# A change to a kernel

A Trainium2 kernel in raw Bass. Each change is traced through the code before it is run; then its result is given, and at the end why.

## The inputs

The reference program's inputs, by name, type and shape:

~~~text
x: float32 [16, 256, 128]
ctx_768: float32 [16, 64, 96]
L0_attn_Wq: float32 [128, 128]
L0_attn_bq: float32 [128]
L0_attn_Wk: float32 [128, 128]
L0_attn_bk: float32 [128]
L0_attn_Wv: float32 [128, 128]
L0_attn_bv: float32 [128]
L0_attn_Wo: float32 [128, 128]
L0_attn_bo: float32 [128]
L0_xattn_Wq: float32 [128, 128]
L0_xattn_bq: float32 [128]
L0_xattn_Wk: float32 [96, 128]
L0_xattn_bk: float32 [128]
L0_xattn_Wv: float32 [96, 128]
L0_xattn_bv: float32 [128]
L0_xattn_W1: float32 [128, 256]
L0_xattn_b1: float32 [256]
L0_xattn_W2: float32 [256, 128]
L0_xattn_b2: float32 [128]
L0_ffn_router_w: float32 [16, 128]
L0_ffn_gate_up_w: float32 [16, 128, 256]
L0_ffn_down_w: float32 [16, 128, 128]
L0_ffn_shared_gate_w: float32 [256, 128]
L0_ffn_shared_up_w: float32 [256, 128]
L0_ffn_shared_down_w: float32 [128, 256]
~~~

## The kernel

This version passes the check below. Parts that the changes do not touch are left out, as marked.

~~~python
import numpy as np
import concourse.bass as bass
from concourse import mybir
from contextlib import ExitStack
F32 = mybir.dt.float32
BF16 = mybir.dt.bfloat16
I32 = mybir.dt.int32
U32 = mybir.dt.uint32
ACT = mybir.ActivationFunctionType
ALU = mybir.AluOpType
AX = mybir.AxisListType
B, S, E = 16, 256, 128
M, EC = 64, 96
H, D = 16, 8
BLOCK, NGLOB = 64, 8
NB = S // BLOCK
PAIRS = H // 2
NT = B * S // 128
NE, TOPK, ED, SD = 16, 2, 128, 256
CAP = B * S + 128
# ... lines 21 to 27 stand in the diff
RUNS = [(GLOBALS[0], 1, 1, 0), (GLOBALS[1], GLOBALS[3] - GLOBALS[1], 4, 1), (GLOBALS[2], GLOBALS[4] - GLOBALS[2], 3, 5)]
G_ORDER = [a + s * i for a, s, c, _ in RUNS for i in range(c)]
assert sorted(G_ORDER) == GLOBALS
Q_PART = (0, 0, 0, 1, 1, 2)
K_PART = (0, 1, 2, 0, 1, 0)
NP = len(Q_PART)
# ... lines 34 to 36 left out
def constant_columns():
    p = np.arange(128)
    c = {}
    c["ident"] = np.eye(128)
# ... lines 41 to 51 left out
    c["experts"] = np.concatenate([np.tile(e, (128, 1)), np.tile(e * CAP, (128, 1)), p[:, None]], axis=1)
    c["ahead"] = np.concatenate([(p[:, None] < p[None, :]), np.ones((128, 128))], axis=1)
    return c
def shape_constants():
    p, t, k = np.arange(128)[:, None, None], np.arange(NT)[None, :, None], np.arange(TOPK)[None, None, :]
    row_of = ((t * 128 + p) * TOPK + k).reshape(128, NT * TOPK)
    return {"constants": np.concatenate(list(constant_columns().values()), axis=1).astype(np.float32),
            "row_of": np.concatenate([row_of, ROWS + 128 * np.arange(2 * NE)[None, :] + np.arange(128)[:, None]], axis=1).astype(np.int32)}
def at_least(eng, sem, value):
    if not isinstance(value, int) or value > 0:
        eng.wait_ge(sem, value)
def decoder(nc, t, out, phases="ABC"):
    ctx = ExitStack()
    with ctx:
        def sb(name, shape, dt=F32):
            return ctx.enter_context(nc.sbuf_tensor(name, shape, dt))
# ... lines 68 to 78 left out
        e_ = Sems("expert_")
        h_ = Sems("shared_")
        g_ = Sems("gather_")
        X = sb("x_rows", [128, NT, E])
        constants = sb("constants", list(t["constants"].shape))
        held, at = {}, 0
# ... lines 85 to 87 left out
        ident, same_head, outside, head_of_row = (held[n] for n in ("ident", "same_head", "outside", "head_of_row"))
# ... lines 89 to 106 left out
        wgu = sb("wgu", [E, NE, 2 * ED])
# ... lines 108 to 148 left out
        wd = kbd[0][:, :, :, :, :].rearrange("p j n a k -> p (j n a k)").bitcast(F32).rearrange("p (e c) -> p e c", c=E)
        zero_rows = sb("zero_rows", [128, 2 * NE - 1 + SLOT])
        row_of = sb("row_of", list(t["row_of"].shape), I32)
        st3, mv3 = sb("st3", [128, 2, 6]), sb("mv3", [128, 2, 2])
        veps3, rstd3 = sb("veps3", [128, 2]), sb("rstd3", [128, 2])
        xn3 = [sb(f"xn3_{i}", [128, 2, TOPK, SLOT]) for i in range(2)]
# ... lines 155 to 158 left out
        topf = sb("topf", [128, 2, TOPK])
        onehot = sb("onehot", [128, NT, TOPK, NE])
        topv = sb("topv", [128, NT, TOPK])
# ... lines 162 to 164 left out
        slots = sb("slots", [128, 2 * TOPK])
        picked = sb("picked", [128, 2, TOPK, NE])
        sloti = [sb(f"sloti{i}", [128, 2 * TOPK], I32) for i in range(2)]
        used = [sb(f"used{i}", [128, NE]) for i in range(2)]
        plan = sb("plan", [128, 6, NE])
        plani = sb("plani", [128, 2, NE], I32)
        tile_of = sb("tile_of", [128, 4])
        tails = sb("tails", [1, NE], I32)
# ... lines 173 to 194 stand in the diff
        ys = nc.dram_tensor("expert_out", (ROWS + 2 * NE * 128, E), F32, kind="Internal").ap()
        def loop2(eng, body, n):
            for k in (0, 1):
                body(k, 0, k)
            with eng.Fori(1, n // 2 - 1) as i:
                for k in (0, 1):
                    body(2 * i + k, i, k)
            for k in (0, 1):
# ... lines 203 to 226 stand in the diff
            with eng.Fori(alone // 2, B // 2 - 1) as i:
                body(2 * i, 0, True, True)
                body(2 * i + 1, 1, True, True)
            body(B - 2, 0, True, False)
            body(B - 1, 1, False, False)
        def numbers(eng, where, most):
            return nc.values_load_multi_w_load_instructions(where, engines=[eng.engine], min_val=0, max_val=most,
                                                            skip_runtime_bounds_check_because="the plan keeps them in range")[1]
        CROSS = "B" in phases
        def routed(b):
            return "C" in phases and (not isinstance(b, int) or 0 <= b < B)
        def wait_apart(eng, *waits):
            held = [(sem, v if isinstance(v, int) else eng.to_reg(v)) for sem, v in waits]
            eng.wait_ge(w_("began"), 1)
            for sem, v in held:
                at_least(eng, sem, v)
# ... lines 243 to 245 left out
        def _(sp):
            def load(dst, src, sem="weights", **how):
                sp.dma_start(dst, src, **how).then_inc(w_(sem), 16)
# ... lines 249 to 277 left out
            def regroup(s, b, p, keys):
                at = 0 if keys else S * p
                at_least(sp, s("pair"), 4 * (b - 1))
                for k in range(3):
                    sp.wait_ge(s("part"), 3 * b + k + 1)
                    for i in range(NP):
                        if Q_PART[i] == k:
                            sp.dma_start(qs[p][16 * i:16 * i + 16, :, :], part[:, k, at:at + S]).then_inc(s("got"), 16)
                        if keys and K_PART[i] == k:
                            sp.dma_start(kbd[p][16 * i:16 * i + 16].rearrange("r j n a k -> r j (n a k)"),
                                         part[:, k, S:3 * S]).then_inc(s("got"), 16)
                    if k == 0 and not keys:
                        sp.dma_start(ckbd[p][0:KROWS, :, :, :].rearrange("r j a k -> r j (a k)"),
                                     ck_scr[:, :, :, bass.ds(2 * M * b, 2 * M)].rearrange("i r j n -> (i r) j n")).then_inc(s("got"), 16)
                        at_least(sp, s("od"), b - 1)
                        sp.dma_start(cvbd[p][:, :, :], cvbd_all[:, bass.ds(b, 1), :, :].squeeze(1)).then_inc(s("got"), 16)
                wait_apart(sp, (s("got"), GOT[keys] * b + GOT[keys]))
            regroup(s_, 0, 0, True)
            sp.wait_ge(w_("ckpart"), 3)
            for i, k in enumerate(K_PART):
                sp.dma_start(ck_scr[i].rearrange("r j n -> (r j) n"), ckpart[:, k].rearrange("p b a k -> p (b a k)")).then_inc(w_("ck_put"), 16)
            sp.wait_ge(w_("ck_put"), 16 * NP)
            load(wgu[:, :, :], t["L0_ffn_gate_up_w"].rearrange("e c h -> c e h"), "experts")
            loop(sp, lambda b, p, one, two: one and regroup(s_, b + 1, 1 - p, True))
            if "B" in phases:
                sp.wait_ge(w_("cv"), 8)
                regroup(c_, 0, 0, False)
                sp.wait_ge(w_("set"), 5)
                for e in range(NE):
                    sp.dma_start(xs[NE * CAP + 128 * e:NE * CAP + 128 * (e + 1), :], zero_rows[:, NE + e:NE + e + SLOT]).then_inc(e_("zeros"), 16)
                sp.wait_ge(s_("pair"), 4 * B)
                load(wd, t["L0_ffn_down_w"].rearrange("e c h -> c e h"), "experts")
                loop(sp, lambda b, p, one, two: one and regroup(c_, b + 1, 1 - p, False))
            ov = out.rearrange("b (u p) c -> p (b u) c", p=128)
            if "C" not in phases:
                sp.wait_ge((c_ if "B" in phases else s_)("x_new"), B)
                sp.dma_start(ov, X[:, :, :]).then_inc(w_("stored"), 16)
                sp.wait_ge(w_("stored"), 16)
                return
            sp.wait_ge(r_("tails"), 1)
            with sp.Fori(0, NE // 4) as i:
                for q, end in enumerate(numbers(sp, tails[0:1, bass.ds(4 * i, 4)], NE * CAP - 128)):
                    sp.dma_start(xs[bass.ds(end, 128), :], zero_rows[:, bass.ds(4 * i + q, SLOT)]).then_inc(e_("zeros"), 16)
# ... lines 321 to 343 stand in the diff
        def _(pool):
            g = nc.gpsimd
            def rstd_of(s, b, mv=mv, veps=veps, rstd=rstd):
                wait_apart(pool, (s("aggr"), 2 * b + 2), (s("norm"), 2 * b))
                g.tensor_scalar(veps[:, :], mv[:, :, 1], EPS, None, ALU.add).then_inc(s("veps"), 1)
                pool.wait_ge(s("veps"), b + 1)
# ... lines 350 to 359 left out
            g.tensor_copy(identb[:, :], ident).then_inc(w_("ordered"), 1)
            g.memset(cvbd_all[:, :, :, :], 0.0).then_inc(w_("zeroed"), 1)
            g.memset(ck32, 0.0).then_inc(w_("zeroed"), 1)
            def add_bias(s, b, bias):
                pool.wait_ge(s("norm"), 2 * b + 2)
                g.tensor_tensor(X[:, bass.ds(2 * b, 2), :], X[:, bass.ds(2 * b, 2), :],
                                bias.unsqueeze(1).to_broadcast([128, 2, E]), ALU.add).then_inc(s("x_biased"), 1)
            def self_start(b, p):
                wait_apart(pool, (s_("xnT"), b + 1), (s_("vtok_ps"), b))
                for first, step, n, to in RUNS:
                    last = g.tensor_copy(xg[:, :, to:to + n],
                                         xnT[:, first:first + step * (n - 1) + 1:step].unsqueeze(1).to_broadcast([128, H, n]))
                last.then_inc(s_("xg"), 1)
                pool.wait_ge(s_("qk32"), 4 * b + 4)
                for dst, of in ((kg, k32), (qg, qkz)):
                    for first, step, n, to in RUNS:
                        src = of[p][:, first:first + step * (n - 1) + 1:step]
                        last = g.tensor_tensor(dst[p][:, :, to:to + n], src.unsqueeze(1).to_broadcast([128, H, n]),
                                               head_of_row[:, :].unsqueeze(2).to_broadcast([128, H, n]), ALU.mult)
                    last.then_inc(s_("kgqg"), 1)
            def self_body(b, p, one, two):
# ... lines 381 to 389 left out
                g.tensor_tensor(v, v, outside[:, :].unsqueeze(2).to_broadcast([128, NB, BLOCK]), ALU.mult).then_inc(s_("gmasked"), 1)
                wait_apart(pool, (s_("gq_rcp"), b + 1))
                g.tensor_scalar(pgq[:, :], pgq[:, :], gstat[:, 3:4], None, ALU.mult).then_inc(s_("gq_norm"), 1)
# ... lines 393 to 405 left out
            g.tensor_copy(zero_rows[:, E:E + 2 * NE].bitcast(I32), row_of[:, NT * TOPK:]).then_inc(w_("set"), 1)
# ... lines 407 to 413 left out
            if "B" in phases:
                def route_slots(b, p):
# ... lines 416 to 420 left out
                    for u in range(2):
                        g.tensor_tensor(picked[:, u, :, :], onehot[:, bass.ds(2 * b + u, 1), :, :].squeeze(1),
                                        rowpos[:, u, :].unsqueeze(1).to_broadcast([128, TOPK, NE]), ALU.mult).then_inc(r_("picked"), 1)
# ... lines 424 to 432 left out
                    g.tensor_copy(xn3[p][:, :, :, E:E + 1].rearrange("p u k o -> p (u k) o").bitcast(I32),
                                  row_of[:, bass.ds(4 * b, 4)].unsqueeze(2)).then_inc(r_("named"), 1)
                    g.tensor_copy(sloti[p][:, :], slots[:, :]).then_inc(r_("slot"), 1)
                def scatter(b, p):
                    wait_apart(pool, (r_("slot"), b + 1), (r_("named"), b + 1), (r_("twin"), b + 1), (r_("sent"), 64 * b))
                    for u in range(2):
                        for k in range(TOPK):
                            pool.indirect_dma_start(xs, bass.IndirectOffsetOnAxis(sloti[p][:, 2 * u + k:2 * u + k + 1], 0),
# ... lines 441 to 447 left out
                def cross_body(b, p, one, two):
                    add_bias(c_, b, rows[:, 1, :])
                    if two:
                        rstd_of(c_, b + 2)
                    route(b, p)
                loop(pool, cross_body, 4)
# ... lines 454 to 464 stand in the diff
            def context_biases():
                dve.wait_ge(w_("setup_ps"), 2)
                v.tensor_tensor(bo_[:, :], MISC[:, 0:E], rows[:, 0, :], ALU.add).then_inc(w_("bo_"), 1)
                v.tensor_tensor(cb1_[:, :], MISC[:, E:E + 2], cols[:, 6:8], ALU.add).then_inc(w_("bo_"), 1)
            def context_parts():
                dve.wait_ge(w_("ck32"), 4)
# ... lines 471 to 477 left out
            def stats(s, b, arrived, st=st, mv=mv):
                arrived(b)
                for u in range(2):
                    v.bn_stats(st[:, u, :], X[:, bass.ds(2 * b + u, 1), :].squeeze(1)).then_inc(s("stats"), 1)
# ... lines 482 to 484 left out
            def normalise(s, b):
                dve.wait_ge(s("rstd"), b + 1)
                at_least(dve, s("xT_ps"), b)
                for u in range(2):
                    v.tensor_scalar(xn[:, u, :], X[:, bass.ds(2 * b + u, 1), :].squeeze(1), mv[:, u, 0:1], rstd[:, u:u + 1],
                                    ALU.subtract, ALU.mult).then_inc(s("norm"), 1)
            def split_rest(s, b, p, n, at=0):
                r = res[:, 0:n]
                dve.wait_ge(s("part"), 3 * b + 1)
                v.tensor_tensor(r, qkz[p][:, 0:n], part[:, 0, at:at + n], ALU.subtract).then_inc(s("res"), 1)
                dve.wait_ge(s("res"), b + 1)
                v.tensor_copy(part[:, 1, at:at + n], r).then_inc(s("part"), 1)
                dve.wait_ge(s("part"), 3 * b + 2)
                v.tensor_tensor(part[:, 2, at:at + n], r, part[:, 1, at:at + n], ALU.subtract).then_inc(s("part"), 1)
            def row_max(s, b, u, half):
                use = 4 * b + 2 * u + half
                dve.wait_ge(s("scores"), use + 1)
                bank = P1[half]
                v.tensor_reduce(nmax[:, u, 8 * half:8 * half + 8], bank[:, :].rearrange("p (h k) -> p h k", k=64),
# ... lines 504 to 515 left out
            def attended(s, b):
# ... lines 517 to 519 left out
                v.tensor_tensor(attT[:, :], OD[:, 0:S], rden[:, :], ALU.mult).then_inc(s("attT"), 1)
# ... lines 521 to 525 left out
            def self_vg(b, p):
                dve.wait_ge(s_("vtok_ps"), b + 1)
                v.tensor_tensor(vg[p][:, :], A1[:, 2 * E:3 * E], same_head[:, :], ALU.mult).then_inc(s_("vg"), 1)
# ... lines 529 to 535 left out
            def self_body(b, p, one, two):
# ... lines 537 to 551 left out
                v.tensor_scalar(gstat[:, 1:2], gstat[:, 0:1], SCALE, None, ALU.mult).then_inc(s_("gq_bias"), 1)
# ... lines 553 to 569 left out
                elif CROSS:
                    dve.wait_ge(s_("xT_ps"), B)
# ... lines 572 to 574 left out
                v.tensor_tensor(gtmp[:, :, :], MISC[:, 0:128].rearrange("p (h g) -> p h g", g=NGLOB),
                                same_head[:, ::D].unsqueeze(2).to_broadcast([128, H, NGLOB]), ALU.mult).then_inc(s_("gtmp"), 1)
# ... lines 577 to 604 left out
            if "B" in phases:
                def cross_end(b):
                    dve.wait_ge(c_("y_ps"), b + 1)
# ... lines 608 to 611 left out
                def route_normalise(b, p):
# ... lines 613 to 616 left out
                    for u in range(2):
                        v.tensor_scalar(xn3[p][:, u, 0, 0:E], X[:, bass.ds(2 * b + u, 1), :].squeeze(1), mv3[:, u, 0:1],
                                        rstd3[:, u:u + 1], ALU.subtract, ALU.mult).then_inc(r_("norm"), 1)
                def route_pick(b):
# ... lines 621 to 628 left out
                    v.tensor_copy(topf[:, :, :], topi[:, :, 0:TOPK]).then_inc(r_("topf"), 1)
                    dve.wait_ge(r_("topf"), b + 1)
                    for u in range(2):
                        v.tensor_tensor(onehot[:, bass.ds(2 * b + u, 1), :, :].squeeze(1), number.unsqueeze(1).to_broadcast([128, TOPK, NE]),
                                        topf[:, u, :].unsqueeze(2).to_broadcast([128, TOPK, NE]), ALU.is_equal).then_inc(r_("onehot"), 1)
                    dve.wait_ge(r_("onehot"), 2 * b + 2)
                    oh = onehot[:, bass.ds(2 * b, 2), :, :]
# ... lines 636 to 643 left out
                def cross_body(b, p, one, two):
# ... lines 645 to 653 left out
                    if not isinstance(b, int) or b > 0:
# ... lines 655 to 667 left out
            if "C" in phases:
                def shared_gated(u, c, bank):
                    dve.wait_ge(h_("silu"), 2 * u + c + 1)
                    at_least(dve, h_("y_ps"), u)
                    v.tensor_tensor(shs[:, c, :], bank[:, :], sgs[:, c, :], ALU.mult).then_inc(h_("h"), 1)
                def shared_end(u, bank):
# ... lines 674 to 688 stand in the diff
                    step[0] += 1
                    ins.then_inc(r_("plan"), 1)
                    dve.wait_ge(r_("plan"), step[0])
                end = used[0]
                dve.wait_ge(r_("slot"), B)
                v.tensor_copy(tails[0:1, :], end[0:1, :]).then_inc(r_("tails"), 1)
# ... lines 695 to 699 left out
                then(v.tensor_tensor_scan(plan[:, CUM, :], plan[:, ONE, :], plan[:, TL, :], 0.0, ALU.mult, ALU.add))
                then(v.tensor_scalar(plan[:, MET, :], plan[:, CUM, :], experts[:, 2 * NE:2 * NE + 1], None, ALU.is_le))
                then(v.tensor_tensor(plan[:, AHEAD, :], plan[:, MET, :], plan[:, TL, :], ALU.mult))
                then(v.tensor_reduce(tile_of[:, 0:1], plan[:, MET, :], AX.X, ALU.add))
                then(v.tensor_reduce(tile_of[:, 1:2], plan[:, AHEAD, :], AX.X, ALU.add))
                then(v.tensor_tensor(tile_of[:, 2:3], experts[:, 2 * NE:2 * NE + 1], tile_of[:, 1:2], ALU.subtract))
                then(v.tensor_scalar(tile_of[:, 2:3], tile_of[:, 2:3], 128.0, None, ALU.mult))
# ... lines 707 to 738 stand in the diff
                    last.then_inc(g_("x_out"), 1)
                dve.wait_ge(h_("x"), B // 2)
                for b in range(B):
                    combine(b)
        @block.scalar
        def _(act):
            a_ = nc.scalar
            def context():
                act.wait_ge(w_("setup_ps"), 1)
                for i in range(2):
                    a_.copy(ctxT[:, 512 * i:512 * i + 512], PS[2 + i][0:EC, :]).then_inc(w_("ctxT"), 1)
                act.wait_ge(w_("zeroed"), 2)
                for i in range(2):
                    act.wait_ge(w_("setup_ps"), 2 + i + 1)
                    for a in range(2):
                        h = slice(64 * a, 64 * a + 64)
                        a_.activation(ck32[h, 8 * i:8 * i + 8, a, :], PS[4 + i][h, :].rearrange("p (b k) -> p b k", k=M), ACT.Identity,
                                      bias=cols[h, 4:5]).then_inc(w_("ck32"), 1)
                for i in range(4):
                    act.wait_ge(w_("setup_ps"), 4 + i + 1)
                    value_cells(a_, cvbd_all[:, 4 * i:4 * i + 4, :, :], PS[CV_BANKS[i]], w_("cv"))
                act.wait_ge(w_("setup_ps"), 9)
                a_.copy(rwT[:, :], PS[4][:, 0:NE]).then_inc(w_("turned"), 1)
                for i in range(2):
                    a_.copy(shT[:, 3 * i:3 * i + 3, :], PS[5 + i][:, 0:384].rearrange("p (i c) -> p i c", i=3)).then_inc(w_("turned"), 1)
            def self_start(b, p):
                act.wait_ge(s_("xT_ps"), b + 1)
                at_least(act, s_("vtok_ps"), b)
                a_.copy(xnT[:, :], A0[:, 0:S]).then_inc(s_("xnT"), 1)
            def first_part(s, b, p, n, made, got, at=0):
                act.wait_ge(s("qk32"), made)
                at_least(act, s("got"), got)
                a_.copy(part[:, 0, at:at + n], qkz[p][:, 0:n]).then_inc(s("part"), 1)
            def self_start2(b, p):
                act.wait_ge(s_("qk_ps"), 2 * b + 2)
                a_.activation(qkz[p][:, 0:S], A0[:, 0:S], ACT.Identity, bias=cols[:, 0:1]).then_inc(s_("qk32"), 1)
                kz = qkz[p][:, S:3 * S].rearrange("p (n a k) -> p n a k", a=2, k=BLOCK)
                for a in range(2):
                    h = slice(64 * a, 64 * a + 64)
                    a_.activation(kz[h, :, a, :], A0[h, S:2 * S].rearrange("p (n k) -> p n k", k=BLOCK), ACT.Identity,
                                  bias=cols[h, 1:2]).then_inc(s_("qk32"), 1)
                first_part(s_, b, p, 3 * S, 4 * b + 3, GOT[True] * b)
                a_.activation(k32[p][:, :], A0[:, S:2 * S], ACT.Identity, bias=cols[:, 1:2]).then_inc(s_("qk32"), 1)
            def self_start_values(b, p):
                act.wait_ge(s_("vdup_ps"), b + 1)
                value_cells(a_, vbd[p][:, :, :, :], A1, s_("vbd"))
            def self_start3(b, p):
                act.wait_ge(s_("vtok_ps"), b + 1)
                act.wait_ge(s_("vg"), b + 1)
                a_.copy(vtok[p][:, :, :], A1[:, 0:2 * E].rearrange("p (u c) -> p u c", u=2)).then_inc(s_("vtok"), 1)
# ... lines 789 to 795 left out
            def cross_start(b, p):
                act.wait_ge(c_("xT_ps"), b + 1)
                a_.copy(xnT[:, :], A0[:, 0:S]).then_inc(c_("xnT"), 1)
            def cross_start2(b, p):
                act.wait_ge(c_("q_ps"), b + 1)
                a_.activation(qkz[p][:, 0:S], A0[:, 0:S], ACT.Identity, bias=cols[:, 3:4]).then_inc(c_("qk32"), 1)
                if isinstance(b, int) and b == 0:
                    act.wait_ge(s_("got"), GOT[True] * B)
                first_part(c_, b, p, S, b + 1, GOT[False] * (b - 1), p * S)
            def cross_hidden(b):
                act.wait_ge(c_("h_ps"), b + 1)
                for i in range(2):
                    a_.activation(hT[:, i, :], MISC[:, i * S:(i + 1) * S], ACT.Relu, bias=cb1_[:, i:i + 1]).then_inc(c_("h"), 1)
            def self_body(b, p, one, two):
# ... lines 810 to 826 left out
                a_.activation(probs_g[:, :], P2[0][:, 0:S], ACT.Exp, scale=SCALE).then_inc(s_("gexp"), 1)
# ... lines 828 to 830 left out
                a_.copy(pgqT[:, :, :], MISC[:, 0:256].rearrange("p (u c) -> p u c", u=2)).then_inc(s_("pgqT"), 1)
# ... lines 832 to 838 left out
            if "B" in phases:
                def route_turn(b):
                    act.wait_ge(r_("xT_ps"), b + 1)
                    at_least(act, r_("logit_ps"), b)
                    a_.copy(x3s[:, :], A1[:, 0:S]).then_inc(r_("xnT"), 1)
                    a_.copy(x3T[:, bass.ds(S * b, S)], A1[:, 0:S]).then_inc(r_("xnT"), 1)
                def route_twin(b, p):
                    act.wait_ge(r_("norm"), 2 * b + 2)
                    a_.copy(xn3[p][:, :, 1, 0:E], xn3[p][:, :, 0, 0:E]).then_inc(r_("twin"), 1)
                def route_logits(b):
                    act.wait_ge(r_("logit_ps"), b + 1)
                    at_least(act, r_("topi"), 2 * b)
                    a_.copy(logits[:, :, :], MISC[:, 0:2 * NE].rearrange("p (u e) -> p u e", e=NE)).then_inc(r_("logits"), 1)
                def route_counts(b):
                    act.wait_ge(r_("count_ps"), b + 1)
                    at_least(act, r_("rowpos"), 2 * b)
                    a_.copy(counts[:, :, :], MISC[:, 0:3 * NE].rearrange("p (i e) -> p i e", e=NE)).then_inc(r_("counts"), 1)
                def cross_body(b, p, one, two):
# ... lines 857 to 860 left out
                    if not isinstance(b, int) or b > 0:
# ... lines 862 to 879 left out
            if "C" in phases:
                act.wait_ge(r_("both"), B)
                a_.activation(gate[:, :], topv[:, :, :].rearrange("p t k -> p (t k)"), ACT.Exp, scale=-1.0).then_inc(g_("gate_exp"), 1)
                def shared_silu(u, c, bank):
                    act.wait_ge(h_("gu_ps"), 2 * u + c + 1)
                    at_least(act, h_("h"), 2 * (u - 1) + c + 1)
                    a_.activation(sgs[:, c, :], bank[:, :], ACT.Silu).then_inc(h_("silu"), 1)
# ... lines 887 to 911 stand in the diff
            pe.wait_ge(w_("weights"), 16 * W_LOADS)
            def context():
                pe.wait_ge(w_("later"), 16 * W_LATER)
                for i in range(B * M // 128):
                    last = tr(PS[2 + i // 4][0:EC, (i % 4) * 128:(i % 4) * 128 + 128], ctx_rows[:, i, :], ident[:, :])
                last.then_inc(w_("setup_ps"), 1)
                mm(MISC[:, 0:E], cols[:, 2:3].to_broadcast([128, 128]), wo[:, :], start=True, stop=True)
                for i in range(2):
                    last = mm(MISC[:, E + i:E + i + 1], cw1[:, i * 128:(i + 1) * 128], cols[:, 5:6], start=True, stop=True)
# ... lines 921 to 923 left out
                for i in range(2):
                    mm(PS[4 + i][:, :], cwk[:, :], ctxT[:, 512 * i:512 * i + 512], start=True, stop=True).then_inc(w_("setup_ps"), 1)
                for i in range(4):
                    if CV_BANKS[i] == 7:
                        pe.wait_ge(w_("bo_"), 2)
                    for j in range(4):
                        bb = 4 * i + j
                        for a in range(2):
                            last = mm(PS[CV_BANKS[i]][64 * a:64 * a + 64, j * 128:(j + 1) * 128], ctxT[:, bb * M:(bb + 1) * M], cwv[:, :],
# ... lines 933 to 936 left out
                tr(PS[4][:, 0:NE], rw_rows[:, :], ident[0:NE, 0:NE])
                for i in range(6):
                    last = tr(PS[5 + i // 3][:, (i % 3) * 128:(i % 3) * 128 + 128], sh_rows[:, i, :], ident[:, :])
                last.then_inc(w_("setup_ps"), 1)
                pe.wait_ge(w_("turned"), 3)
# ... lines 942 to 944 left out
            def columns(s, b, free):
                pe.wait_ge(s("norm"), 2 * b + 2)
                at_least(pe, s("qk32"), free * b)
                for u in range(2):
                    last = tr(A0[:, u * 128:(u + 1) * 128], xn[:, u, :], ident[:, :])
                last.then_inc(s("xT_ps"), 1)
            def self_project(b, p):
                pe.wait_ge(s_("xnT"), b + 1)
                for i, w in enumerate((wq, wk)):
                    mm(A0[:, i * S:(i + 1) * S], w[:, :], xnT[:, :], start=True, stop=True).then_inc(s_("qk_ps"), 1)
# ... lines 955 to 992 left out
            def cross_project(b, p):
                pe.wait_ge(c_("xnT"), b + 1)
                mm(A0[:, 0:S], cwq[:, :], xnT[:, :], start=True, stop=True).then_inc(c_("q_ps"), 1)
            def self_body(b, p, one, two):
# ... lines 997 to 1001 left out
                pe.wait_ge(s_("got"), GOT[True] * b + GOT[True])
                for u in range(2):
                    for half in range(2):
                        if u == 0:
                            at_least(pe, s_("mT") if half else s_("nmax"), (3 * b if half else 4 * b))
                        else:
                            pe.wait_ge(s_("nmax"), 4 * b + half + 1)
# ... lines 1009 to 1026 left out
                mm(MISC[:, 0:S], qg[p][:, :, :].rearrange("p h g -> p (h g)"), k32[p][:, :], start=True, stop=True).then_inc(s_("gq_ps"), 1)
# ... lines 1028 to 1053 left out
                mm(P2[0][:, 0:S], shift_glob[SHIFT:128, :], qs[p][SHIFT:128, 0, :], start=False, stop=True).then_inc(s_("gk_ps"), 1)
# ... lines 1055 to 1060 left out
                mm(OD[:, S:2 * S], same_head[:, :], probs_g[:, :], start=False, stop=True, skip_group_check=True).then_inc(s_("od"), 1)
# ... lines 1062 to 1077 left out
            if "B" in phases:
# ... lines 1079 to 1083 left out
                def cross_out(b):
# ... lines 1085 to 1088 left out
                    last.then_inc(c_("y_ps"), 1)
                def route_turn(b, p):
# ... lines 1091 to 1094 left out
                    last.then_inc(r_("xT_ps"), 1)
# ... lines 1096 to 1100 left out
                def route_count(b):
# ... lines 1102 to 1106 left out
                    mm(MISC[:, 2 * NE:3 * NE], aheadb[:, 128:256], both[:, 1, :], start=False, stop=True).then_inc(r_("count_ps"), 1)
                def cross_body(b, p, one, two):
                    if one:
                        columns(c_, b + 1, 1)
                    pe.wait_ge(c_("got"), GOT[False] * b + GOT[False])
                    for u in range(2):
                        for half in range(2):
                            if u == 0:
                                at_least(pe, c_("mT") if half else c_("nmax"), (3 * b if half else 4 * b))
                            else:
                                pe.wait_ge(c_("nmax"), 4 * b + half + 1)
# ... lines 1118 to 1127 left out
                    if not isinstance(b, int) or b > 0:
# ... lines 1129 to 1132 left out
                    def pair(i):
                        pe.wait_ge(c_("mT"), 3 * b + (2 if i < 2 else 3))
                        for jj, j in enumerate(STEP_PAIRS[i]):
                            last = mm(P2[i % 2][:, jj * S:(jj + 1) * S], ckbd[p][:, j, :, :].rearrange("p a k -> p (a k)"), qs[p][:, j, :],
# ... lines 1137 to 1166 left out
                        at_least(pe, r_("counts"), b)
                        route_logits(b)
                        route_count(b)
            if "C" in phases:
                def shared_in(u, c, banks):
                    at_least(pe, h_("h"), 2 * u + c - (0 if banks is SHARED_IN else 1))
# ... lines 1173 to 1233 stand in the diff
        src = bank[64 * a:64 * a + 64, :].rearrange("p (ng jj a d) -> p ng jj a d", jj=2, a=2, d=D)[:, :, :, a, :]
        full = dst[64 * a:64 * a + 64].rearrange("p n (g jj) c -> p (n g) (jj c)", jj=2)
        for jj in range(2):
            cell = jj * 48 + a * D
            last = eng.copy(full[:, :, cell:cell + D], src[:, :, jj, :])
        last.then_inc(sem, 1)
# ... lines 1240 to 1257 left out
~~~

## The check

Each version is built for the chip and then run in the instruction-level simulator with its race detector on. The run must end, and the outputs must be finite and agree with the reference within bounds. A version can fail by a data race, a semaphore race, a deadlock, NaN or inf, wrong values, a read of memory that it has not written, or a refusal by the build. The simulator fills memory that was never written with NaN and refuses most reads of bytes that still belong to an earlier tile.

## Change 1, to the kernel above

~~~diff
--- before.py
+++ after.py
@@ -21,7 +21,7 @@
 TILES = B * S * TOPK // 128 + NE
 ROWS = B * S * TOPK
 SLOT = E + 16
-RING = 8
+RING, BACK = 16, 8
 EPS = 1e-5
 SCALE = 1.0 / float(np.sqrt(D))
 GLOBALS = [int(g) for g in np.linspace(0, S - 1, NGLOB)]
@@ -173,22 +173,21 @@
         tile_row = sb("tile_row", [1, 2, 128], I32)
         gate = sb("gate", [128, NT * TOPK])
         xt = [sb(f"xt{i}", [128, SLOT]) for i in range(RING)]
-        xtT = [sb(f"xtT{i}", [E, 128]) for i in range(2)]
-        sg = [sb(f"sg{i}", [128, ED]) for i in range(2)]
-        eh = [sb(f"eh{i}", [128, ED]) for i in range(2)]
-        ehT = [sb(f"ehT{i}", [ED, 128]) for i in range(2)]
-        ey = [sb(f"ey{i}", [128, E]) for i in range(4)]
+        turned = [sb(f"turned{i}", [128, 2 * 2 * 128]) for i in range(2)]
+        sg = [sb(f"sg{i}", [128, 2, ED]) for i in range(2)]
+        eh = [sb(f"eh{i}", [128, 2, ED]) for i in range(2)]
+        ey = [sb(f"ey{i}", [128, 2, E]) for i in range(4)]
         sgs = probs[:, 0:4, :].rearrange("p (c i) n -> p c (i n)", c=2)
         shs = probs[:, 4:8, :].rearrange("p (c i) n -> p c (i n)", c=2)
         ring_space = [qs[0][:, :, :].rearrange("p j q -> p (j q)"), qs[1][:, :, :].rearrange("p j q -> p (j q)"),
                       kbd[1][:, :, :, :, :].rearrange("p j n a k -> p (j n a k)")]
         yrow = [ring_space[min(i // 2, 2)][:, 1024 * (i - 2 * min(i // 2, 2)):1024 * (i - 2 * min(i // 2, 2)) + 1024].bitcast(F32)
-                .rearrange("p (k c) -> p k c", c=E) for i in range(RING)]
+                .rearrange("p (k c) -> p k c", c=E) for i in range(BACK)]
         CV_BANKS = (2, 3, 6, 7)
         PS = [ctx.enter_context(nc.psum_tensor(f"ps{i}", [128, 512], F32)) for i in range(8)]
         A0, A1, MISC = PS[0], PS[1], PS[7]
         P1, P2, OD = PS[2:4], PS[4:6], PS[6]
-        XT, GU, HT, YT = PS[0], PS[1:3], PS[3], PS[4]
+        TT, GU, YT = PS[0:2], PS[2:4], PS[4]
         SHARED_IN, SHARED_OUT = PS[5:7], PS[7]
         ck_scr = nc.dram_tensor("ck_scr", (NP, 2 * D, PAIRS, 2 * B * M), BF16, kind="Internal").ap()
         xs = nc.dram_tensor("expert_in", (NE * CAP + NE * 128, SLOT), F32, kind="Internal").ap()
@@ -203,24 +202,32 @@
                 body(n - 2 + k, n // 2 - 1, k)
         EARLY = 2
         MIXED = B // 2 - EARLY
-        def skewed(eng, stages, n, mixed=None):
-            most = max(lag for _, lag in stages)
-            def at(k, i, q):
-                for f, lag in stages:
-                    if not isinstance(k, int) or 0 <= k - lag < n:
-                        f(k - lag, i - (lag + RING - 1 - q) // RING, (q - lag) % RING)
-            for k in range(RING):
-                at(k, 0, k)
-            with eng.Fori(1, MIXED + 1) as i:
-                for q in range(RING):
+        TURNS = RING // 2
+        STEPS = TILES // 2
+        MIXES = MIXED // 2
+        def step_loop(eng, step, most, before=None, mixed=None):
+            if before:
+                before(0)
+            for s in range(TURNS):
+                step(s, 0, s)
+            with eng.Fori(1, MIXES + 1) as i:
+                if before:
+                    before(i)
+                for q in range(TURNS):
+                    step(TURNS * i + q, i, q)
                     if mixed:
-                        mixed(i + EARLY - 1, q)
-                    at(RING * i + q, i, q)
-            with eng.Fori(MIXED + 1, n // RING) as i:
-                for q in range(RING):
-                    at(RING * i + q, i, q)
-            for k in range(n, n + most):
-                at(k, k // RING, k % RING)
+                        mixed(2 * i + EARLY - 2 + q // 4, q % 4)
+            with eng.Fori(MIXES + 1, STEPS // TURNS) as i:
+                if before:
+                    before(i)
+                for q in range(TURNS):
+                    step(TURNS * i + q, i, q)
+            if most and before:
+                before(STEPS // TURNS)
+            for s in range(STEPS, STEPS + most):
+                step(s, s // TURNS, s % TURNS)
+        def due(m):
+            return not isinstance(m, int) or 0 <= m < STEPS
         def loop(eng, body, alone=2):
             for b in range(alone):
                 body(b, b % 2, True, True)
@@ -321,23 +328,27 @@
             sp.wait_ge(e_("zeros"), 16 * 2 * NE)
             sp.wait_ge(r_("sent"), 64 * B)
             sp.wait_ge(e_("tile_row"), 1)
-            def tile_in(k, i, p):
-                wait_apart(sp, (e_("xT_ps"), k - 3), (e_(f"out{p % 4}"), 16 * (2 * i + p // 4 - 1) if not isinstance(i, int) or i > 0 else 0))
-                first = sp.value_load(tile_row[0:1, 0, bass.ds(k, 1)], min_val=0, max_val=NE * CAP + 128 * (NE - 1))
-                sp.dma_start(xt[p][:, :], xs[bass.ds(first, 128), :]).then_inc(e_(f"in{p % 4}"), 16)
-            skewed(sp, [(tile_in, 0)], TILES)
+            first = []
+            def load_first(i):
+                first[:] = numbers(sp, tile_row[0:1, 0, bass.ds(RING * i, RING)], NE * CAP + 128 * (NE - 1))
+            def tiles_in(s, i, q):
+                wait_apart(sp, (e_("tt_ps"), s - 3 if not isinstance(s, int) or s > 3 else 0),
+                           *(((e_(f"out{q % 4}"), 32 * (2 * i + q // 4 - 1)),) if not isinstance(i, int) or i > 0 else ()))
+                for p in (2 * q, 2 * q + 1):
+                    sp.dma_start(xt[p][:, :], xs[bass.ds(first[p], 128), :]).then_inc(e_(f"in{q % 4}"), 16)
+            step_loop(sp, tiles_in, 0, load_first)
             def rows_back(b):
-                got, base = (g_(f"got{b % 4}"), 0) if b % RING < 4 else (e_(f"in{b % 4}"), 16 * (TILES // 4))
-                sp.dma_start(yrow[b % RING][:, :, :].rearrange("p (u k) c -> p u (k c)", k=TOPK),
+                got, base = (g_(f"got{b % 4}"), 0) if b % BACK < 4 else (e_(f"in{b % 4}"), 16 * (TILES // 4))
+                sp.dma_start(yrow[b % BACK][:, :, :].rearrange("p (u k) c -> p u (k c)", k=TOPK),
                              ys[512 * b:512 * (b + 1), :].rearrange("(u p k) c -> p u (k c)", p=128, k=TOPK)).then_inc(got, 16)
             for q in range(4):
                 sp.wait_ge(e_(f"out{q}"), 16 * (TILES // 4))
-            for b in range(RING):
+            for b in range(BACK):
                 rows_back(b)
             for b in range(B):
                 sp.wait_ge(g_("x_out"), b + 1)
-                if b + RING < B:
-                    rows_back(b + RING)
+                if b + BACK < B:
+                    rows_back(b + BACK)
                 sp.dma_start(ov[:, 2 * b:2 * b + 2, :], X[:, 2 * b:2 * b + 2, :]).then_inc(w_("stored"), 16)
             sp.wait_ge(w_("stored"), 16 * B)
         @block.gpsimd
@@ -454,11 +465,13 @@
                 route(B, 0)
                 route(B + 1, 1)
             if "C" in phases:
-                def rows_out(k, i, p):
-                    wait_apart(pool, (e_("y"), k + 1))
-                    pool.indirect_dma_start(ys, bass.IndirectOffsetOnAxis(xt[p][:, E:E + 1].bitcast(I32), 0),
-                                            ey[p % 4][:, :], None).then_inc(e_(f"out{p % 4}"), 16)
-                skewed(pool, [(rows_out, 0)], TILES)
+                def rows_out(s, i, q):
+                    wait_apart(pool, (e_("y"), s + 1))
+                    for j in range(2):
+                        p = 2 * q + j
+                        pool.indirect_dma_start(ys, bass.IndirectOffsetOnAxis(xt[p][:, E:E + 1].bitcast(I32), 0),
+                                                ey[q % 4][:, j, :], None).then_inc(e_(f"out{q % 4}"), 16)
+                step_loop(pool, rows_out, 0)
         @block.vector
         def _(dve):
             v = nc.vector
@@ -674,15 +687,11 @@
                     dve.wait_ge(h_("y_ps"), u + 1)
                     xu = X[:, bass.ds(4 * u, 4), :]
                     v.tensor_tensor(xu, bank[:, :].rearrange("p (t c) -> p t c", t=4), xu, ALU.add).then_inc(h_("x"), 1)
-                def shared(u):
-                    for c in range(2):
-                        shared_gated(u, c, (SHARED_IN[1], GU[1])[c])
-                    shared_end(u, (SHARED_OUT, HT)[u])
                 def mixed(u, q):
-                    if q in (1, 4):
-                        shared_gated(u, q // 4, SHARED_IN[1])
-                    if q == 7:
-                        shared_end(u, SHARED_OUT)
+                    if q == 0:
+                        shared_end(u - 1, SHARED_OUT)
+                    if q in (1, 2):
+                        shared_gated(u, q - 1, SHARED_IN[1])
                 COUNT, TL, CUM, MET, AHEAD, ONE = range(6)
                 step = [0]
                 def then(ins):
@@ -707,32 +716,41 @@
                 then(v.scalar_tensor_tensor(tile_of[:, 2:3], tile_of[:, 0:1], float(CAP), tile_of[:, 2:3], ALU.mult, ALU.add))
                 then(v.tensor_scalar(tile_of[:, 2:3], tile_of[:, 2:3], float(NE * CAP + 128 * (NE - 1)), None, ALU.min))
                 v.tensor_scalar(tile_of[:, 3:4], tile_of[:, 0:1], float(NE - 1), None, ALU.min).then_inc(e_("tile_of"), 1)
-                shared(0)
+                shared_gated(0, 0, SHARED_IN[1])
+                shared_gated(0, 1, GU[1])
+                shared_end(0, YT)
                 dve.wait_ge(e_("map_ps"), 1)
-                v.tensor_copy(tile_row[0:1, :, :], XT[0:1, 0:256].rearrange("p (i k) -> p i k", i=2)).then_inc(e_("tile_row"), 1)
-                shared(1)
+                v.tensor_copy(tile_row[0:1, :, :], TT[0][0:1, 0:256].rearrange("p (i k) -> p i k", i=2)).then_inc(e_("tile_row"), 1)
+                shared_gated(1, 0, SHARED_IN[1])
+                shared_gated(1, 1, GU[1])
                 dve.wait_ge(g_("gate_exp"), 1)
                 then(v.tensor_scalar(gate[:, :], gate[:, :], 1.0, None, ALU.add))
                 then(v.reciprocal(gate[:, :], gate[:, :]))
-                def tile(k, i, p):
-                    dve.wait_ge(e_("silu"), k + 1)
-                    at_least(dve, e_("hT_ps"), k - 1)
-                    p = p % 2
-                    v.tensor_tensor(eh[p][:, :], GU[p][:, ED:2 * ED], sg[p][:, :], ALU.mult).then_inc(e_("h"), 1)
-                def tile_end(k, i, p):
-                    dve.wait_ge(e_("y_ps"), k + 1)
-                    at_least(dve, e_(f"out{p % 4}"), 16 * (2 * i + p // 4))
-                    v.tensor_copy(ey[p % 4][:, :], YT[:, 0:E]).then_inc(e_("y"), 1)
-                skewed(dve, [(tile, 0), (tile_end, 2)], TILES, mixed)
+                def gated(m, p):
+                    dve.wait_ge(e_("silu"), m + 1)
+                    at_least(dve, e_("tt_ps"), m + 2 if not isinstance(m, int) or m > 1 else 0)
+                    up = GU[p][:, :].rearrange("p (j h) -> p j h", j=2)[:, :, ED:2 * ED]
+                    v.tensor_tensor(eh[p][:, :, :], up, sg[p][:, :, :], ALU.mult).then_inc(e_("h"), 1)
+                def evict(m, q, before):
+                    dve.wait_ge(e_("y_ps"), m + 1)
+                    at_least(dve, e_(f"out{q % 4}"), 32 * before)
+                    v.tensor_copy(ey[q % 4][:, :, :], YT[:, 0:2 * E].rearrange("p (j c) -> p j c", j=2)).then_inc(e_("y"), 1)
+                def step(s, i, q):
+                    if due(s - 1):
+                        gated(s - 1, (q + 1) % 2)
+                    if due(s - 4):
+                        evict(s - 4, q, 2 * i + q // 4 - 1)
+                step_loop(dve, step, 4, None, mixed)
+                shared_end(B // 2 - 1, SHARED_OUT)
                 def combine(b):
-                    got, base = (g_(f"got{b % 4}"), 0) if b % RING < 4 else (e_(f"in{b % 4}"), 16 * (TILES // 4))
-                    dve.wait_ge(got, base + 16 * (b // RING + 1))
+                    got, base = (g_(f"got{b % 4}"), 0) if b % BACK < 4 else (e_(f"in{b % 4}"), 16 * (TILES // 4))
+                    dve.wait_ge(got, base + 16 * (b // BACK + 1))
                     for u in range(2):
                         xu = X[:, 2 * b + u:2 * b + u + 1, :].squeeze(1)
                         for k in range(TOPK):
                             if k:
                                 dve.wait_ge(g_("first"), 2 * b + u + 1)
-                            last = v.scalar_tensor_tensor(xu, yrow[b % RING][:, 2 * u + k, :], gate[:, 4 * b + 2 * u + k:4 * b + 2 * u + k + 1], xu,
+                            last = v.scalar_tensor_tensor(xu, yrow[b % BACK][:, 2 * u + k, :], gate[:, 4 * b + 2 * u + k:4 * b + 2 * u + k + 1], xu,
                                                           ALU.mult, ALU.add)
                             if k == 0:
                                 last.then_inc(g_("first"), 1)
@@ -887,25 +905,26 @@
                 for u in range(EARLY):
                     for c in range(2):
                         shared_silu(u, c, (SHARED_IN[0], GU[0])[c])
+                def copy(s, p):
+                    act.wait_ge(e_("tt_ps"), s + 1)
+                    at_least(act, e_("gu_ps"), min(s - 1, STEPS) if isinstance(s, int) else s - 1)
+                    at_least(act, e_("y_ps"), s - 4)
+                    a, z = 0 if due(s) else 256, 512 if due(s - 3) else 256
+                    a_.copy(turned[p][:, a:z], TT[p][:, a:z]).then_inc(e_("turned"), 1)
+                def silu(m, p):
+                    act.wait_ge(e_("gu_ps"), m + 1)
+                    at_least(act, e_("h"), m - 1)
+                    gates = GU[p][:, :].rearrange("p (j h) -> p j h", j=2)[:, :, 0:ED]
+                    a_.activation(sg[p][:, :, :], gates, ACT.Silu).then_inc(e_("silu"), 1)
+                def step(s, i, q):
+                    if due(s) or due(s - 3):
+                        copy(s, q % 2)
+                    if due(s - 1):
+                        silu(s - 1, (q + 1) % 2)
                 def mixed(u, q):
-                    if q in (1, 4):
-                        shared_silu(u, q // 4, SHARED_IN[0])
-                def turn(k, i, p):
-                    act.wait_ge(e_("xT_ps"), k + 1)
-                    at_least(act, e_("gu_ps"), k - 1)
-                    p = p % 2
-                    a_.copy(xtT[p][:, :], XT[:, 0:128]).then_inc(e_("xtT"), 1)
-                def silu(k, i, p):
-                    act.wait_ge(e_("gu_ps"), k + 1)
-                    at_least(act, e_("h"), k - 1)
-                    p = p % 2
-                    a_.activation(sg[p][:, :], GU[p][:, 0:ED], ACT.Silu).then_inc(e_("silu"), 1)
-                def turn_h(k, i, p):
-                    act.wait_ge(e_("hT_ps"), k + 1)
-                    at_least(act, e_("y_ps"), k - 1)
-                    p = p % 2
-                    a_.copy(ehT[p][:, :], HT[:, 0:128]).then_inc(e_("ehT"), 1)
-                skewed(act, [(turn, 0), (silu, 1), (turn_h, 2)], TILES, mixed)
+                    if q in (0, 1):
+                        shared_silu(u, q, SHARED_IN[0])
+                step_loop(act, step, 3, None, mixed)
         @block.tensor
         def _(pe):
             mm, tr = nc.tensor.matmul, nc.tensor.transpose
@@ -1173,61 +1192,75 @@
                     for k in range(2):
                         last = mm(banks[k][:, :], shT[:, 2 * k + c, :], x3T[:, bass.ds(512 * u, 512)], start=True, stop=True)
                     last.then_inc(h_("gu_ps"), 1)
-                def shared_out(u, half, bank):
-                    if half == 0:
-                        pe.wait_ge(h_("h"), 2 * u + 2)
-                        at_least(pe, h_("x"), u)
-                    for j in (2 * half, 2 * half + 1):
+                def shared_out(u, bank):
+                    pe.wait_ge(h_("h"), 2 * u + 2)
+                    at_least(pe, h_("x"), u)
+                    for j in range(4):
                         for c in range(2):
                             last = mm(bank[:, j * E:(j + 1) * E], shs[:, c, j * 128:(j + 1) * 128], shT[:, 4 + c, :], start=(c == 0), stop=(c == 1))
-                    if half == 1:
-                        last.then_inc(h_("y_ps"), 1)
+                    last.then_inc(h_("y_ps"), 1)
                 def shared(u):
                     shared_in(u, 0, SHARED_IN)
                     shared_in(u, 1, GU)
-                    for half in range(2):
-                        shared_out(u, half, (SHARED_OUT, HT)[u])
+                    shared_out(u, (YT, SHARED_OUT)[u])
                 def mixed(u, q):
-                    if q in (0, 3):
-                        shared_in(u, q // 3, SHARED_IN)
-                    if q in (6, 7):
-                        shared_out(u, q - 6, SHARED_OUT)
+                    if q in (0, 1):
+                        shared_in(u, q, SHARED_IN)
+                    if q == 3:
+                        shared_out(u, SHARED_OUT)
                 pe.wait_ge(r_("xnT"), 2 * B)
                 pe.wait_ge(c_("x_new"), B)
                 pe.wait_ge(r_("counts"), B)
                 shared(0)
                 pe.wait_ge(e_("tile_of"), 1)
                 for i in range(2):
-                    last = tr(XT[0:1, i * 128:(i + 1) * 128], tile_of[:, 2 + i:3 + i], ident[:, :])
+                    last = tr(TT[0][0:1, i * 128:(i + 1) * 128], tile_of[:, 2 + i:3 + i], ident[:, :])
                 last.then_inc(e_("map_ps"), 1)
                 shared(1)
-                pe.wait_ge(h_("x"), EARLY)
+                pe.wait_ge(h_("x"), 1)
+                pe.wait_ge(h_("h"), 4)
                 pe.wait_ge(e_("tile_row"), 1)
                 pe.wait_ge(w_("experts"), 32)
-                def expert_of(k):
-                    return pe.value_load(tile_row[0:1, 1, bass.ds(k, 1)], min_val=0, max_val=NE - 1)
-                def turn(k, i, p):
-                    pe.wait_ge(e_(f"in{p % 4}"), 16 * (2 * i + p // 4 + 1))
-                    at_least(pe, e_("xtT"), k)
-                    tr(XT[:, 0:128], xt[p][:, 0:E], ident[:, :]).then_inc(e_("xT_ps"), 1)
-                def gate_up(k, i, p):
-                    which = expert_of(k)
-                    p = p % 2
-                    pe.wait_ge(e_("xtT"), k + 1)
-                    at_least(pe, e_("h"), k - 1)
-                    mm(GU[p][:, 0:2 * ED], xtT[p][:, :], wgu[:, bass.ds(which, 1), :].squeeze(1), start=True, stop=True).then_inc(e_("gu_ps"), 1)
-                def turn_h(k, i, p):
-                    p = p % 2
-                    pe.wait_ge(e_("h"), k + 1)
-                    at_least(pe, e_("ehT"), k)
-                    tr(HT[:, 0:128], eh[p][:, :], ident[:, :]).then_inc(e_("hT_ps"), 1)
-                def down(k, i, p):
-                    which = expert_of(k)
-                    p = p % 2
-                    pe.wait_ge(e_("ehT"), k + 1)
-                    at_least(pe, e_("y"), k)
-                    mm(YT[:, 0:E], ehT[p][:, :], wd[:, bass.ds(which, 1), :].squeeze(1), start=True, stop=True).then_inc(e_("y_ps"), 1)
-                skewed(pe, [(turn, 0), (gate_up, 1), (turn_h, 2), (down, 3)], TILES, mixed)
+                expert = {}
+                def load_experts(i):
+                    where = i if isinstance(i, int) else 1
+                    tiles = range(-8 if where else 0, RING - 2 if where < STEPS // TURNS else 0)
+                    held = numbers(pe, tile_row[0:1, 1, bass.ds(RING * i + tiles[0], len(tiles))], NE - 1)
+                    expert.clear()
+                    expert.update(zip(tiles, held))
+                def turns(s, i, q):
+                    at_least(pe, e_("turned"), s - 1)
+                    if due(s):
+                        pe.wait_ge(e_(f"in{q % 4}"), 32 * (2 * i + q // 4 + 1))
+                        for j in range(2):
+                            last = tr(TT[q % 2][:, 128 * j:128 * j + 128], xt[2 * q + j][:, 0:E], ident[:, :])
+                    if due(s - 3):
+                        pe.wait_ge(e_("h"), s - 2)
+                        for j in range(2):
+                            last = tr(TT[q % 2][:, 256 + 128 * j:384 + 128 * j], eh[(q + 1) % 2][:, j, :], ident[:, :])
+                    last.then_inc(e_("tt_ps"), 1)
+                def gate_up(m, p, tile):
+                    pe.wait_ge(e_("turned"), m + 1)
+                    at_least(pe, e_("h"), m - 1)
+                    for j in range(2):
+                        last = mm(GU[p][:, 2 * ED * j:2 * ED * j + 2 * ED], turned[p][:, 128 * j:128 * j + 128],
+                                  wgu[:, bass.ds(expert[tile + j], 1), :].squeeze(1), start=True, stop=True)
+                    last.then_inc(e_("gu_ps"), 1)
+                def down(m, p, tile):
+                    pe.wait_ge(e_("turned"), m + 4)
+                    at_least(pe, e_("y"), m)
+                    for j in range(2):
+                        last = mm(YT[:, E * j:E * j + E], turned[p][:, 256 + 128 * j:384 + 128 * j],
+                                  wd[:, bass.ds(expert[tile + j], 1), :].squeeze(1), start=True, stop=True)
+                    last.then_inc(e_("y_ps"), 1)
+                def step(s, i, q):
+                    if due(s) or due(s - 3):
+                        turns(s, i, q)
+                    if due(s - 1):
+                        gate_up(s - 1, (q + 1) % 2, 2 * q - 2)
+                    if due(s - 4):
+                        down(s - 4, (q + 1) % 2, 2 * q - 8)
+                step_loop(pe, step, 4, load_experts, mixed)
 W_LOADS, W_LATER = 6, 19
 def value_cells(eng, dst, bank, sem):
     for a in range(2):
~~~

### Trace

1. Hunks in order.
 - Constants: RING 8→16, BACK=8 added.
 - SBUF: 16 xt slots; `turned` replaces xtT and ehT; sg, eh and ey hold two tiles.
 - PSUM: TT=PS0,1; GU=PS2,3; YT=PS4.
 - `skewed` becomes `step_loop`, with TURNS=8, STEPS=40, MIXES=3.
 - SP: two loads per step on in0..3, and 16 row numbers per trip.
 - rows_back uses BACK.
 - Pool: two scatters per step on out0..3.
 - DVE: gated, evict and the deferred shared_end.
 - ACT: copy and silu.
 - PE: turns, gate_up, down, 14/22/8 expert numbers, and a new shared_out placement.

2. Trips. TILES = 64+16 = 80, so STEPS = 40. The unrolled part runs s=0..7, `Fori(1, 4)` runs 8..31, `Fori(4, 5)` runs 32..39, and the tail starts at 40. Mixed units are `2 * i + EARLY - 2 + q // 4`: i=1 gives 2,3; i=2 gives 4,5; i=3 gives 6,7. With units 0 and 1 done early, all eight are covered once.

3. Loads. Can two steps share an `in` count and satisfy PE early? PE waits `32 * (2 * i + q // 4 + 1)`; s=9 (i=1,q=1) gives 96, which is steps 1, 5, 9. SP issues step 13 on in1 only after tt_ps ≥ 10, so turns(9) has already passed its wait. Each wait therefore needs every increment issued so far, and a partial mix from the 16 DMA engines cannot meet it. The final count is 10*32 = 320 = 16*(80//4), the base rows_back uses.

4. xt reuse. At s=8 slots 0,1 are rewritten. tt_ps ≥ 5 covers turns(0), and out0 ≥ 32*(2+0-1) = 32 covers rows_out(0), which also reads the index column. Could rows_out(4) supply part of that 32? evict(4) happens at s=8 with before = 2+0-1 = 1, so DVE waits out0 ≥ 32 before y reaches 5, and Pool's rows_out(4) waits y ≥ 5. Steps on one out semaphore are serial. At s=36 (i=4,q=4), out0 ≥ 32*8 = 256 covers steps 0,4,..,28, and slot 8's previous step is 28.

5. TT banks. turns(s) waits turned ≥ s-1, so copy(s-2) has left that bank. copy(s) waits tt_ps ≥ s+1. PE and ACT never share a TT bank. For s=0..2 only columns 0:256 are written, and copy takes z=256. For s=40..42 only 256:512 is new and a=256. No unwritten column is read.

6. `turned`. Its low half was read by gate_up(s-2), and copy waits gu_ps ≥ s-1. Its high half from copy(s-2) holds step s-5, read by down(s-5), and copy waits y_ps ≥ s-4. At s=42 `min(s - 1, STEPS)` gives 40, which PE does reach. down(m) waits turned ≥ m+4, and m=39 asks for 43: copies 0..42 make exactly 43.

7. eh, sg, GU. gated(m) overwrites eh[m%2], last read at turns(m+1) for m-2. tt_ps ≥ m+2 counts it. m=39 needs 41, met at s=40. PE's eh index `(q + 1) % 2` equals (s-3)%2. silu(m) waits h ≥ m-1 for sg. gate_up(m) waits h ≥ m-1 for GU, and gated(m-2) follows silu(m-2), so ACT's read is included. DVE reads GU[p] only after silu(m), so there is no collision. gated has one PSUM and one SBUF input, which is legal.

8. YT and ey. down(m) waits y ≥ m, and evict(m) waits y_ps ≥ m+1. evict at s=40 has before = 10-1 = 9 = 36//4; at s=7 it is 0, the first use of ey[3]. rows_out takes ey[s%4], the slot evict(m) filled as (m+4)%4.

9. Bank capacity. TT takes 4*128=512 columns, GU 2*256=512 and YT 256, each within one 2 KiB bank. Two `start=True` products share a GU bank. Does the second damage the first? The Trainium skill's PSUM page states that `first_mm` clears bits and not data; both halves are single closed products on disjoint columns, so nothing accumulates afterwards.

10. Early shared work. shared(0) uses PS5,6, then PS2,3, then YT. These banks formerly belonged to the attention; PE first waits c_("x_new") ≥ B and r_("counts") ≥ B. The last attention readers are partly left out, but x_new comes at the end of that chain. DVE runs shared_end(0, YT) before map_ps, and PE issues the map after shared_out(0). shared(1) waits h ≥ 2 for both input banks, then h ≥ 4 and x ≥ 1 for shared_out. PE enters the loop with x ≥ 1 (YT free), h ≥ 4 (GU free) and tile_row ≥ 1 (TT[0] free). shared_end(1) is no longer awaited there; its bank is PS7, next written in shared_out(2) behind x ≥ 2.

11. Does the mixed group cycle? For u=2:
 - q=0: PE shared_in (h ≥ 4), ACT silu, DVE shared_end(1).
 - q=1: DVE gated makes h=5, PE shared_in waits h ≥ 5, ACT silu follows.
 - q=2: DVE makes h=6.
 - q=3: PE shared_out waits h ≥ 6 and x ≥ 2.
 DVE step s needs only PE and ACT work of step s, issued before their mixed calls. No cycle. shs is rewritten behind y_ps ≥ u. Ends 1..6 run in the loop and 7 after it, so x reaches 8 for the combine.

12. Step-level cycle. PE step s needs copy(s-1), gated(s-3) and evict(s-5). copy(s) needs gate_up(s-2) and down(s-5), both in PE step s-1. SP at s needs evict(s-8), reached at step s-4. All point backwards.

13. Expert numbers. At i=0, keys 0..13 serve gate_up up to 2*7-2+1=13 and down up to 7. A loop trip has -8..13, reading tile_row from 16i-8; i=4 covers 56..77. The tail has -8..-1 from 72; s=40 uses -2,-1 and -8,-7, and s=43 uses -2,-1. SP's 16 numbers match p=0..15, and it has no tail. At most 22 values are live on PE; the Trainium skill does not give a register limit, and no printed line shows it exceeded.

14. rows_back and yrow. With BACK=8, slots, semaphores and bases equal the former ones. SP waits each out ≥ 320 first, covering all scatters.

15. Space. xt grows by 8*1088 = 8704 bytes. The pair buffers go from 6144 to 12288. The growth is 14848 bytes per partition; the total cannot be formed because many allocations are left out. This stays an open risk.

16. Weighing. No race, cycle or wrong index follows from the printed lines. The riskiest new access is the reload of an xt slot while its index column feeds a scatter. The out wait of `32 * (2 * i + q // 4 - 1)` closes it, helped by evict's own wait that serialises each out semaphore. What remains is a build refusal over SBUF space or registers, which the visible lines do not establish. The forecast is a pass.

Verdict before the run: it passes the check (chance of passing: 77 in 100).

### Result

The version passed the check. It also gave the right result on a Trainium2 chip.

## Why change 1 passed

A near version deadlocked:

~~~text
DeadlockException: Deadlock detected!
simulate(): machine quiescent with 5 timeline(s) still parked — deadlock:
  The program has branches, so an instruction said to be still to come may never run.
  Core 0: ACT is stuck at I-4561 (EventSemaphore, just before kernel.py:913): expert_gu_ps (Sem248) is 40 and must be >= 41. Everything found on this core that adds to it has run; PE I-7619 (Matmult, kernel.py:1246) is the last in program order.
  Core 0: SP is stuck at I-911 (DMACopy, kernel.py:342): expert_out3 (Sem129) is 288 and must be >= 320. PL I-1906 (DMACopy, kernel.py:472) adds 16 on each pass of its loop, and PL is stuck in that loop at I-1937; 3 more instructions would add to it.
[cut]
~~~

From that version to this one:

~~~diff
--- before.py
+++ after.py
@@ -729,5 +729,5 @@
                 def gated(m, p):
                     dve.wait_ge(e_("silu"), m + 1)
-                    at_least(dve, e_("tt_ps"), m + 2)
+                    at_least(dve, e_("tt_ps"), m + 2 if not isinstance(m, int) or m > 1 else 0)
                     up = GU[p][:, :].rearrange("p (j h) -> p j h", j=2)[:, :, ED:2 * ED]
                     v.tensor_tensor(eh[p][:, :, :], up, sg[p][:, :, :], ALU.mult).then_inc(e_("h"), 1)
@@ -908,5 +908,5 @@
                 def copy(s, p):
                     act.wait_ge(e_("tt_ps"), s + 1)
-                    at_least(act, e_("gu_ps"), s - 1)
+                    at_least(act, e_("gu_ps"), min(s - 1, STEPS) if isinstance(s, int) else s - 1)
                     at_least(act, e_("y_ps"), s - 4)
                     a, z = 0 if due(s) else 256, 512 if due(s - 3) else 256
~~~

The likeliest place to break was the drain tail. PE transposes serve both input tiles and hidden tiles, so ACT's `copy` runs for s=0..42, while `gate_up` runs only for 40 steps. `copy(s)` guards the low half of `turned[p]` with a wait on `gu_ps`. Written as `s - 1`, that wait asks 40 at s=41 and 41 at s=42, but `gate_up` adds only 40. `min(s - 1, STEPS)` caps it at 40, and nothing is lost: after `gate_up(39)` the low half has no reader left.

The near version's message shows this directly: `expert_gu_ps` "is 40 and must be >= 41", and everything that adds to it has run. Without `copy(42)`, `turned` stays at 42 and `down(39)`, which needs 43, cannot run. So `evict(39)` and the last two scatters on `out3` are missing: 9·32 = 288 of the 320 that SP waits for.

The other differing line, in `gated`, is not the cause. For m=0 and 1 it drops waits for tt_ps 2 and 3, which PE's steps 1 and 2 supply; no earlier hidden tile occupies `eh` there.

The deciding rule comes from the code and is confirmed by the message: a wait may not exceed the total its producer adds.

The trace in hindsight. The forecast was right. Step 6 decided it: "At s=42 `min(s - 1, STEPS)` gives 40", with 43 copies for `down(39)`.

Step 15 is false: "8*1088 = 8704 bytes". E is 128, so SLOT is 144 and a slot takes 576 bytes; eight more take 4608. "The growth is 14848 bytes" should be 4608 + 6144 = 10752.

Step 11 is false in "DVE step s needs only PE and ACT work of step s": `evict` also waits for `out` ≥ `32 * before`, whose last contributor is rows_out(s-8). That points backwards, so no cycle follows.

Step 10 leans on left-out attention lines and step 13 leaves a register limit open. The pass settles that the build found space and registers.

To carry over. When stages merged into one instruction stream end at different steps, compute each wait in the drain tail and compare it with the total its producer ever adds; a wait for buffer reuse must be capped at that total.
